# A change to a kernel

A Trainium2 kernel in raw Bass. Each change is traced through the code before it is run; then its result is given, and at the end why.

## The inputs

From the reference program:

~~~python
kernel_name = 'mk_seq_postln_d1_jaxref_r8_f17f9a'
_drawn_inputs = setup_inputs
def setup_inputs(seed: int=0):
    np.random.seed(seed)
    _w = jnp.asarray
    def _L0_attn_setup():
        import jax, jax.numpy as jnp
        import numpy as np
        H, KV, HD, HID = (32, 8, 128, 512)
        THETA, FACTOR, HI_FF, LO_FF, ORIG_MAX = (500000.0, 8.0, 4.0, 1.0, 1024)
        def _llama3_inv_freq():
            inv = 1.0 / THETA ** (np.arange(0, HD, 2, dtype=np.float64) / HD)
            wavelen = 2.0 * np.pi / inv
            low_wl = ORIG_MAX / LO_FF
            high_wl = ORIG_MAX / HI_FF
            smooth = (ORIG_MAX / wavelen - LO_FF) / (HI_FF - LO_FF)
            scaled = np.where(wavelen > low_wl, inv / FACTOR, inv)
            mid = (wavelen <= low_wl) & (wavelen >= high_wl)
            scaled = np.where(mid, (1 - smooth) * inv / FACTOR + smooth * inv, scaled)
            return scaled.astype(np.float32)
        def _rope_cos_sin(T):
            inv = _llama3_inv_freq()
            pos = np.arange(T, dtype=np.float32)
            freqs = pos[:, None] * inv[None, :]
            emb = np.concatenate([freqs, freqs], axis=-1)
            return (jnp.asarray(np.cos(emb)), jnp.asarray(np.sin(emb)))
        def _rotate_half(x):
            x1, x2 = jnp.split(x, 2, axis=-1)
            return jnp.concatenate([-x2, x1], axis=-1)
        key = jax.random.key(seed)
        ks = jax.random.split(key, 5)
        s = 1.0 / np.sqrt(HID)
        return {'x': jax.random.normal(ks[0], (1, 256, HID), jnp.float32), 'wq': jax.random.normal(ks[1], (HID, H * HD), jnp.float32) * s, 'wk': jax.random.normal(ks[2], (HID, KV * HD), jnp.float32) * s, 'wv': jax.random.normal(ks[3], (HID, KV * HD), jnp.float32) * s, 'wo': jax.random.normal(ks[4], (H * HD, HID), jnp.float32) * s}
    _L0_attn_in = _L0_attn_setup()
    def _L0_ffn_setup():
        import jax, jax.numpy as jnp
        import numpy as np
        RMS_EPS = 1e-05
        key = jax.random.key(seed)
        k1, k2, k3, k4 = jax.random.split(key, 4)
        B, S, H, I = (1, 256, 512, 1792)
        x = jax.random.normal(k1, (B, S, H), dtype=jnp.float32)
        ln_w = jnp.ones((H,), dtype=jnp.float32)
        gate_w = jax.random.normal(k2, (I, H), dtype=jnp.float32) * 0.02
        up_w = jax.random.normal(k3, (I, H), dtype=jnp.float32) * 0.02
        down_w = jax.random.normal(k4, (H, I), dtype=jnp.float32) * 0.02
        return {'x': x, 'ln_w': ln_w, 'gate_w': gate_w, 'up_w': up_w, 'down_w': down_w}
    _L0_ffn_in = _L0_ffn_setup()
    _d = {'L0_attn_x': _L0_attn_in['x'], 'L0_attn_wq': _L0_attn_in['wq'], 'L0_attn_wk': _L0_attn_in['wk'], 'L0_attn_wv': _L0_attn_in['wv'], 'L0_attn_wo': _L0_attn_in['wo'], 'L0_ffn_ln_w': _L0_ffn_in['ln_w'], 'L0_ffn_gate_w': _L0_ffn_in['gate_w'], 'L0_ffn_up_w': _L0_ffn_in['up_w'], 'L0_ffn_down_w': _L0_ffn_in['down_w']}
    _x0 = _d['L0_attn_x']
    _d['L0_attn_x'] = jax.random.normal(jax.random.fold_in(jax.random.key(seed), 1), (1, 1024, 512), dtype=_x0.dtype)
    del _x0
    return _d
def setup_inputs(seed=0):
    import zlib
    import numpy as np
    out = dict(_drawn_inputs(seed))
    spreads = {'L0_ffn_ln_w': (1.0, 0.2)}
    factors = {}
    for name, (base, spread) in spreads.items():
        noise = np.random.default_rng([zlib.crc32(name.encode()), seed]).standard_normal(out[name].shape)
        drawn = base * np.exp(spread * noise) if base else spread * noise
        out[name] = jnp.asarray(drawn.astype(out[name].dtype))
    for name, factor in factors.items():
        out[name] = (out[name] * factor).astype(out[name].dtype)
    return out
~~~

## The kernel

This version passes the check below. Parts that the changes do not touch are left out, as marked.

~~~python
from contextlib import ExitStack
import concourse.bass as bass
from concourse import mybir
F32 = mybir.dt.float32
F32R = mybir.dt.float32r
BF16 = mybir.dt.bfloat16
ALU = mybir.AluOpType
ACT = mybir.ActivationFunctionType
AX = mybir.AxisListType
P = 128
HEADS, KV_HEADS, HD = 32, 8, 128
T, HID, INTER = 1024, 512, 1792
REP = HEADS // KV_HEADS
NT = T // P
NC = HID // P
HALF = T // 2
HT = NT // 2
GROUPS = KV_HEADS
PAIRS = INTER // (2 * P)
LN_EPS = 1e-5
RMS_EPS = 1e-5
MASKED = -3.0e38
class Tally:
# ... lines 24 to 32 stand in the diff
    }
    def __init__(self):
        self.n = dict.fromkeys(self.PER, 0)
        self.marks = {}
# ... lines 37 to 41 left out
    def mark(self, name, kind):
        self.marks[name] = (kind, self.n[kind])
    def marked(self, name):
        return self.at(*self.marks[name])
    def add(self, kind, count=1):
        self.n[kind] += count
    def enter(self, group):
        self.group = group
    def leave(self, iterations):
        self.group = 0
        for kind, per in self.PER.items():
# ... lines 53 to 76 stand in the diff
    width = P * (i + 1)
    if width <= 512:
        return [(0, 0, width)]
    return [(0, 0, width // 2), (512, width // 2, width // 2)]
def layer_kernel(nc, x, wq, wk, wv, wo, ln_w, gate_w, up_w, down_w, cos_t, sin_t, out):
# ... lines 82 to 88 left out
    with ExitStack() as ctx:
        def sb(name, shape, dt=F32):
            return ctx.enter_context(nc.sbuf_tensor(name, [P] + shape, dt))
        def sem(name):
            return ctx.enter_context(nc.semaphore(name))
        y = sb("y", [NT, HID])
        xT_hi, xT_lo = sb("xT_hi", [NC, T], F32R), sb("xT_lo", [NC, T], F32R)
        PT_hi, PT_lo = sb("PT_hi", [12, HALF], F32R), sb("PT_lo", [12, HALF], F32R)
        Q_hi, Q_lo = sb("Q_hi", [2, T], F32R), sb("Q_lo", [2, T], F32R)
        K_hi, K_lo = sb("K_hi", [2, T], F32R), sb("K_lo", [2, T], F32R)
        V_hi, V_lo = sb("V_hi", [NT, HD], F32R), sb("V_lo", [NT, HD], F32R)
        O_hi, O_lo = sb("O_hi", [T], F32R), sb("O_lo", [T], F32R)
        V_stage = sb("V_stage", [T])
        cos_sb, sin_sb = sb("cos_sb", [T]), sb("sin_sb", [T])
        wq_raw, wq_hi, wq_lo = sb("wq_raw", [NC, HD]), sb("wq_hi", [NC, HD], F32R), sb("wq_lo", [NC, HD], F32R)
# ... lines 104 to 110 stand in the diff
        neg_max = sb("neg_max", [4])
        row_sum, row_rcp = sb("row_sum", [2, NT]), sb("row_rcp", [2, NT])
        ln_w_sb = sb("ln_w_sb", [NC])
# ... lines 114 to 116 left out
        eps_ln, eps_rms = sb("eps_ln", [1]), sb("eps_rms", [1])
        def part(tensor, at, shape):
# ... lines 119 to 121 left out
        gT = [part(t, 0, (NC, 2 * P)) for t in (PT_hi, PT_lo)]
        uT = [part(t, NC * 2 * P, (NC, 2 * P)) for t in (PT_hi, PT_lo)]
# ... lines 124 to 130 stand in the diff
        ACC = ctx.enter_context(nc.psum_tensor("ACC", [P, 2, HALF], F32))
        xbank = [[S[:, c // 2, (c % 2) * HALF:(c % 2 + 1) * HALF] for c in range(NC)],
                 [TP[:, 0], TP[:, 1], ACC[:, 0], ACC[:, 1]]]
        def pt_views(dst, i, u, bank):
            blocks = min(4, i + 1 - 4 * u)
            row = (0 if i < HT else HT) + 4 * u
            col = (i % HT) * P
            return dst[:, row:row + blocks, col:col + P], TP[:, bank, 0:blocks * P].rearrange("p (a b) -> p a b", b=P)
        x_in, table_in, ln_w_in = [sem("x_in0"), sem("x_in1")], sem("table_in"), sem("ln_w_in")
        wq_in, wkv_in, wo_in = sem("wq_in"), sem("wkv_in"), sem("wo_in")
        gate_in, up_in, down_in = sem("gate_in"), sem("up_in"), sem("down_in")
        const_done = sem("const_done")
        w_hi_done = sem("w_hi_done")
        wq_done, wkv_done, wo_done = sem("wq_done"), sem("wkv_done"), sem("wo_done")
        xt_done, xt_hi_done, xt_lo_done = sem("xt_done"), sem("xt_hi_done"), sem("xt_lo_done")
        score_done = sem("score_done")
        max_done = sem("max_done")
        exp_done = sem("exp_done")
# ... lines 149 to 157 stand in the diff
        rcp_done = sem("rcp_done")
        stats_done = sem("stats_done")
        var_done = sem("var_done")
        std_done = sem("std_done")
        inv_done = sem("inv_done")
        ln_done = sem("ln_done")
        sq_done = sem("sq_done")
        nx_done = sem("nx_done")
# ... lines 166 to 170 left out
        out_ready, out_done = sem("out_ready"), sem("out_done")
        eps_done = sem("eps_done")
        block = ctx.enter_context(nc.Block())
        @block.sync
        def _(sp):
            for half in range(2):
                rows = slice(half * HT, (half + 1) * HT)
                sp.dma_start(y[:, rows, :], x_v[:, rows, :]).then_inc(x_in[half], 16)
                if half == 0:
                    sp.dma_start(wq_raw[:], wq_v[:, :, 0:HD]).then_inc(wq_in, 16)
                    sp.dma_start(wkv_raw[:], wk_v[:, :, 0:HD]).then_inc(wkv_in, 16)
            sp.dma_start(cos_sb[:], cos_t).then_inc(table_in, 16)
            sp.dma_start(sin_sb[:], sin_t).then_inc(table_in, 16)
            sp.wait_ge(wkv_done, 1)
            sp.dma_start(wkv_raw[:], wv_v[:, :, 0:HD]).then_inc(wkv_in, 16)
            with nc.allow_non_contiguous_dma(reason="512 words, once"):
                sp.dma_start(ln_w_sb[:], ln_w_v).then_inc(ln_w_in, 16)
            sp.dma_start(wo_raw[:], wo[0:HD, :]).then_inc(wo_in, 16)
            sp.dma_start(gate_raw[:], gate_w[0:2 * P, :].rearrange("(a p) k -> p a k", p=P)).then_inc(gate_in, 16)
            sp.dma_start(up_raw[:], up_w[0:2 * P, :].rearrange("(a p) k -> p a k", p=P)).then_inc(up_in, 16)
            def load_wq(h):
                sp.wait_ge(wq_done, h)
                sp.dma_start(wq_raw[:], wq_v[:, :, bass.ds(h * HD, HD)]).then_inc(wq_in, 16)
# ... lines 194 to 232 left out
        def _(pool):
# ... lines 234 to 244 left out
            def split(kind, raw, hi, lo, arrived, done):
# ... lines 246 to 248 left out
                nc.gpsimd.tensor_tensor(lo, raw, hi.bitcast(F32), ALU.subtract).then_inc(done, 1)
# ... lines 250 to 254 left out
            def split_wkv():
                split("wkv", flat(wkv_raw), flat(wkv_hi), flat(wkv_lo), wkv_in, wkv_done)
# ... lines 257 to 310 stand in the diff
            with pool.Fori(0, GROUPS - 1) as g:
                n.enter(g)
                k_slot = pool.snap((g + 1) % 2)
# ... lines 314 to 328 left out
        def _(act_e):
            n = Tally()
            def exponent(j, i):
# ... lines 332 to 335 left out
                if width > 512:
                    src = S[:, slot].rearrange("p (a b) -> p a b", a=2)[:, :, 0:width // 2]
                    dst = dst.rearrange("p (a b) -> p a b", a=2)
# ... lines 339 to 341 left out
            def tp_high(i):
                for u in range(tp_banks(i)):
                    act_e.wait_ge(tp_done, n["pt"] + 1)
# ... lines 345 to 379 stand in the diff
                    nc.scalar.activation(xT_hi[:, c, half * HALF:(half + 1) * HALF], banks[c], ACT.Copy,
# ... lines 381 to 389 stand in the diff
            with act_e.Fori(0, GROUPS - 1) as g:
                n.enter(g)
                k_slot = act_e.snap((g + 1) % 2)
                for j, i in LOOP_STEPS:
                    step(j, i, k_slot)
# ... lines 395 to 401 stand in the diff
                act_e.wait_ge(var_done, (half + 1) * HT)
                cols = slice(half * HT, (half + 1) * HT)
                deviation(cols, mean_var[:, cols, 1], eps_ln, 1.0)
            def rms_deviation(half):
                for t in range(half * HT, (half + 1) * HT):
                    act_e.wait_ge(ln_done, t + 1)
                    if t >= 2:
                        act_e.wait_ge(sq_done, t - 1)
# ... lines 410 to 422 left out
            def activation(p, u):
                half, i2 = divmod(u, 2)
                act_e.wait_ge(gu_done, p * 4 + (u + 1))
                nc.scalar.activation(rope_c[:, u % 2], S[:, u % 2, 0:HALF], ACT.Silu).then_inc(silu_done, 1)
                act_e.wait_ge(prod_done, p * 4 + (u + 1))
                nc.scalar.activation(act[0][:, i2, half * HALF:(half + 1) * HALF], rope_s[:, u % 2], ACT.Copy).then_inc(act_hi_done, 1)
            def pair(p, last=False):
                for u in range(4):
                    activation(p, u)
                    if u in (1, 2):
# ... lines 433 to 439 stand in the diff
            rms_deviation(0)
            gate_up_high(2, tp_base)
# ... lines 442 to 460 left out
        def _(dve):
# ... lines 462 to 474 left out
            def tp_low(i):
                for u in range(tp_banks(i)):
                    dve.wait_ge(tp_hi_done, n["pt"] + 1)
                    hi, src = pt_views(PT_hi, i, u, n.n["pt"] % 2)
# ... lines 479 to 542 stand in the diff
            with dve.Fori(0, GROUPS - 1) as g:
                n.enter(g)
# ... lines 545 to 559 left out
            def product(p, u, first=False):
                dve.wait_ge(silu_done, p * 4 + (u + 1))
                if u >= 2 or not first:
                    dve.wait_ge(act_lo_done, p * 4 + (u - 1))
# ... lines 564 to 571 stand in the diff
                    if u in (1, 2):
                        down_low(u - 1, p * 6 + (tp_base + 4))
                for t in range(NT):
                    down_add(p, t)
# ... lines 576 to 582 stand in the diff
                nc.vector.bn_aggr(mean_var[:, t, :], stats[:, t, :]).then_inc(var_done, 1)
            def inverses(turn, cols):
                dve.wait_ge(std_done, turn)
                nc.vector.reciprocal(inv_spread[:, cols], spread[:, cols]).then_inc(inv_done, 1)
# ... lines 587 to 592 left out
            def xT_low(half):
                for c in range(NC):
                    dve.wait_ge(xt_hi_done, (2 + half) * NC + c + 1)
                    cols = slice(half * HALF, (half + 1) * HALF)
                    nc.vector.scalar_tensor_tensor(out=xT_lo[:, c, cols], in0=xbank[half][c], scalar=ln_w_sb[:, c:c + 1],
                                                   in1=xT_hi[:, c, cols].bitcast(F32), op0=ALU.mult,
                                                   op1=ALU.subtract).then_inc(xt_lo_done, 1)
# ... lines 600 to 624 stand in the diff
            inverses(4, cols[1])
            for t in tiles[1]:
# ... lines 627 to 643 left out
            def finish(t):
                inverses(5 + t, slice(t, t + 1))
# ... lines 646 to 652 stand in the diff
        @block.tensor
        def _(pe):
            n = Tally()
            def product(dst, a, b, start, stop):
                nc.tensor.matmul(dst, a[0], b[0], start=start, stop=False)
                nc.tensor.matmul(dst, a[0], b[1], start=False, stop=False)
                return nc.tensor.matmul(dst, a[1], b[0], start=False, stop=stop)
# ... lines 660 to 677 left out
            def transposes(i, tile):
                pe.wait_ge(exp_done, n.at("tile", tile + 1))
                for u in range(tp_banks(i)):
                    bank = n.n["pt"] % 2
                    if n.n["pt"] >= 2:
                        pe.wait_ge(tp_lo_done, n["pt"] - 1)
                    for b in range(4 * u, min(4 * u + 4, i + 1)):
                        last = nc.tensor.transpose(TP[:, bank, (b % 4) * P:(b % 4 + 1) * P],
                                                   probs[:, tile % 2, b * P:(b + 1) * P], ident[:])
# ... lines 687 to 753 stand in the diff
                        last = nc.tensor.transpose(banks[c][:, t * P:(t + 1) * P],
                                                   src(half * HT + t)[:, c * P:(c + 1) * P], ident[:])
                    last.then_inc(xt_done, 1)
            pe.wait_ge(const_done, 7)
            for half in range(2):
# ... lines 759 to 768 stand in the diff
            with pe.Fori(0, GROUPS - 1) as g:
                n.enter(g)
# ... lines 771 to 792 left out
            def gate_up(p, u, first=False):
# ... lines 794 to 796 left out
                cols, rows = slice(half * HALF, (half + 1) * HALF), slice(i2 * P, (i2 + 1) * P)
                for bank, w in enumerate((gT, uT)):
                    for c in range(NC):
                        last = product(S[:, u % 2, bank * HALF:(bank + 1) * HALF], [a[:, c, rows] for a in w],
                                       [a[:, c, cols] for a in (xT_hi, xT_lo)], c == 0, c == NC - 1)
                last.then_inc(gu_done, 1)
# ... lines 803 to 814 stand in the diff
                    down(p, t)
                    if t < 4 and not last:
                        gate_up_transposes(p + 1, t, p * 6 + (tp_base + 6))
            def pair(p, last=False):
                pe.wait_ge(tp_lo_done, p * 6 + (tp_base + 4))
                for u in range(4):
                    gate_up(p, u)
# ... lines 822 to 842 stand in the diff
            down_transposes(0, 0, tp_base + 4)
# ... lines 844 to 867 left out
def kernel(**inputs):
# ... lines 869 to 877 left out
    for name, a in arrays.items():
        args.append(nc.dram_tensor(name, a.shape, mybir.dt.from_np(a.dtype), kind="ExternalInput").ap())
    args.append(nc.dram_tensor("out_0_dram", (1, T, HID), F32, kind="ExternalOutput").ap())
# ... lines 881 to 883 left out
~~~

## The check

Each version is built for the chip and then run in the instruction-level simulator with its race detector on. The run must end, and the outputs must be finite and agree with the reference within bounds. A version can fail by a data race, a semaphore race, a deadlock, NaN or inf, wrong values, a read of memory that it has not written, or a refusal by the build. The simulator fills memory that was never written with NaN and refuses most reads of bytes that still belong to an earlier tile.

## Change 1, to the kernel above

~~~diff
--- before.py
+++ after.py
@@ -24,9 +24,11 @@
     PER = {
         "tile": REP * NT,
         "pt": REP * 12,
-        "unit": REP * 13 + 2,
+        "x": REP * 4 + 6,
+        "copy": REP * 2 + 4,
+        "split": REP * 2 + 2,
+        "y": REP * NT,
         "rope": REP * 2 + 2,
-        "ohi": REP * 2 + 2,
         "recip": REP * 2,
         "wq": REP, "wo": REP, "wkv": 2,
         "stats": 0,
@@ -53,24 +55,37 @@
             self.n[kind] += per * (iterations - 1)
         for name, (kind, local) in self.marks.items():
             self.marks[name] = (kind, local + self.PER[kind] * (iterations - 1))
+def products(kind, half):
+    return {"pv": HT * (half + 1), "vt": HT}.get(kind, NC)
 def extras(j, i, last=False):
-    if i == 0 and j == REP:
-        return [("v", 1)]
-    if i == 1 and j > 0:
-        return [("pv", 1)]
-    if i in (2, 4) and not (last and j == REP - 1):
-        return [("q", i // 4)]
-    if i == 3 and j % REP == 0:
-        return [("vt", 0), ("vt", 1)]
-    if i == 5 and not last and 1 <= j < REP:
-        return [("k", 0), ("k", 1), ("v", 0)][j - 1:j]
+    if i < 2 and j > 0:
+        return [("pv", 1, i * HT, (i + 1) * HT)]
+    if i == 2 and not (last and j == REP - 1):
+        return [("q", 0, 0, NC)]
+    if i in (3, 4) and not (last and j == REP - 1):
+        return [("q", 1, (i - 3) * NC // 2, (i - 2) * NC // 2)]
+    if i in (5, 6) and j % REP == 0:
+        return [("vt", i - 5, 0, HT)]
+    if i in (5, 6) and j < REP - 1 and not last:
+        return [("k", j - 1, (i - 5) * NC // 2, (i - 4) * NC // 2)]
+    if i in (5, 6) and not last:
+        return [("v", i - 5, 0, NC)]
     if i == 7:
-        return [("pv", 0)]
+        return [("pv", 0, 0, HT)]
     return []
+def finished(j, i, last=False):
+    return [(kind, half) for kind, half, _, end in extras(j, i, last) if end == products(kind, half)]
+def ropes(j, i, ago, last=False):
+    j, i = divmod(j * NT + i - ago, NT)
+    return [(j, kind, half) for kind, half in (finished(j, i, last) if j >= 0 else []) if kind in "qk"]
+def rope_count(j, i, steps, last=False):
+    return sum(len(ropes(j, i, ago, last)) for ago in range(1, steps + 1))
 FIRST_HEAD = [(0, i) for i in range(NT)]
 LOOP_STEPS = [(j, i) for j in range(1, REP + 1) for i in range(NT)]
 LAST_STEPS = [(j, i) for j in range(1, REP) for i in range(NT)]
-TAIL = [("y", 0), ("pv", 1)] + [("y", t) for t in range(1, NT)]
+START = [("q", 0), ("k", 0), ("k", 1), ("v", 0), ("v", 1), ("q", 1)]
+def y_bank(t, tail=False):
+    return t % 2 if tail and t >= 2 else 1
 def tp_banks(i):
     return i // 4 + 1
 def score_chunks(i):
@@ -104,7 +119,7 @@
         wkv_raw, wkv_hi, wkv_lo = sb("wkv_raw", [NC, HD]), sb("wkv_hi", [NC, HD], F32R), sb("wkv_lo", [NC, HD], F32R)
         wo_raw, wo_hi, wo_lo = sb("wo_raw", [HID]), sb("wo_hi", [2, HID], F32R), sb("wo_lo", [2, HID], F32R)
         probs = sb("probs", [2, T])
-        rope_c, rope_s, rope_sum = sb("rope_c", [2, HALF]), sb("rope_s", [2, HALF]), sb("rope_sum", [2, HALF])
+        qk_raw, rope_c, rope_s = sb("qk_raw", [2, HALF]), sb("rope_c", [2, HALF]), sb("rope_s", [2, HALF])
         gate_raw, up_raw = sb("gate_raw", [2, HID]), sb("up_raw", [2, HID])
         ident = sb("ident", [P])
         ident_bf, mask_bf = sb("ident_bf", [P], BF16), sb("mask_bf", [P], BF16)
@@ -124,7 +139,7 @@
         dT = [part(t, NC * 4 * P, (2, HID)) for t in (PT_hi, PT_lo)]
         act = [part(t, NC * 4 * P + 2 * HID, (2, T)) for t in (PT_hi, PT_lo)]
         nx = [b[:, k * HID:(k + 1) * HID] for b in (cos_sb, sin_sb) for k in range(2)]
-        nx += [rope_sum[:, 0], rope_sum[:, 1]] + [w[:].rearrange("p a b -> p (a b)") for w in (wq_raw, wkv_raw)]
+        nx += [qk_raw[:, 0], qk_raw[:, 1]] + [w[:].rearrange("p a b -> p (a b)") for w in (wq_raw, wkv_raw)]
         down_raw = part(probs, 0, (NC, 2 * P))
         S = ctx.enter_context(nc.psum_tensor("S", [P, 2, T], F32))
         TP = ctx.enter_context(nc.psum_tensor("TP", [P, 2, HALF], F32))
@@ -149,9 +164,14 @@
         tp_done = sem("tp_done")
         tp_hi_done = sem("tp_hi_done")
         tp_lo_done = sem("tp_lo_done")
-        unit_done = sem("unit_done")
-        unit_free = sem("unit_free")
-        unit_hi_done = sem("unit_hi_done")
+        x_done = sem("x_done")
+        copy_done = sem("copy_done")
+        split_hi_done = sem("split_hi_done")
+        split_done = sem("split_done")
+        y_done = sem("y_done")
+        y_free = sem("y_free")
+        rope_c_done = sem("rope_c_done")
+        rope_s_done = sem("rope_s_done")
         rope_sum_done = sem("rope_sum_done")
         rope_hi_done = sem("rope_hi_done")
         rope_lo_done = sem("rope_lo_done")
@@ -257,54 +277,66 @@
             def split_wo():
                 slot = n.n["wo"] % 2
                 split("wo", wo_raw[:], wo_hi[:, slot], wo_lo[:, slot], wo_in, wo_done)
-            def rope_add():
-                r = n.n["rope"] % 2
-                pool.wait_ge(unit_free, n["unit"] + 1)
+            def rope_cos(half):
+                r, cols = n.n["rope"] % 2, slice(half * HALF, (half + 1) * HALF)
+                pool.wait_ge(copy_done, n["copy"] + 1)
                 if n.n["rope"] >= 2:
                     pool.wait_ge(rope_lo_done, n["rope"] - 1)
-                nc.gpsimd.tensor_tensor(rope_sum[:, r], rope_c[:, r], rope_s[:, r], ALU.add).then_inc(rope_sum_done, 1)
+                nc.gpsimd.tensor_tensor(rope_c[:, r], qk_raw[:, r], cos_sb[:, cols], ALU.mult).then_inc(rope_c_done, 1)
                 n.add("rope")
-            def rope_low(hi, lo):
-                r = (n.n["rope"] - 1) % 2
-                pool.wait_ge(rope_hi_done, n["rope"])
-                nc.gpsimd.tensor_tensor(lo, rope_sum[:, r], hi.bitcast(F32), ALU.subtract).then_inc(rope_lo_done, 1)
+            def rope_add(ago=0):
+                r = (n.n["rope"] - 1 - ago) % 2
+                pool.wait_ge(rope_c_done, n["rope"] - ago)
+                pool.wait_ge(rope_s_done, (n["rope"] - ago) * 2)
+                nc.gpsimd.tensor_tensor(rope_c[:, r], rope_c[:, r], rope_s[:, r], ALU.add).then_inc(rope_sum_done, 1)
+            def rope_low(hi, lo, ago=0):
+                r = (n.n["rope"] - 1 - ago) % 2
+                pool.wait_ge(rope_hi_done, n["rope"] - ago)
+                nc.gpsimd.tensor_tensor(lo, rope_c[:, r], hi.bitcast(F32), ALU.subtract).then_inc(rope_lo_done, 1)
             def half_of(a, slot, half):
                 return a[:, slot, half * HALF:(half + 1) * HALF]
             def k_half(a, slot, half):
                 return a[:, bass.ds(slot, 1), half * HALF:(half + 1) * HALF].rearrange("p a b -> p (a b)")
+            def qk_halves(j, kind, half, k_slot):
+                if kind == "q":
+                    return [half_of(a, (j + 1) % 2, half) for a in (Q_hi, Q_lo)]
+                return [k_half(a, k_slot, half) for a in (K_hi, K_lo)]
             def step(j, i, k_slot, last=False):
-                before = n["unit"]
+                for _ in ropes(j, i, 2, last):
+                    rope_add(rope_count(j, i, 1, last))
+                for which in ropes(j, i, 3, last):
+                    rope_low(*qk_halves(*which, k_slot), rope_count(j, i, 2, last))
                 if i == 3:
-                    pool.wait_ge(unit_done, before)
+                    if j > 0:
+                        pool.wait_ge(y_done, n["y"])
                     split_wo()
                 if i == 5 and not (last and j >= REP - 2):
-                    pool.wait_ge(unit_done, before)
+                    pool.wait_ge(x_done, n["x"])
                     split_wq()
                 if i == 1 and not last and j in (1, 3):
-                    pool.wait_ge(unit_done, before)
+                    pool.wait_ge(x_done, n["x"])
                     split_wkv()
-                for kind, a in extras(j, i, last):
+                for kind, half in finished(j, i, last):
                     if kind in "qk":
+                        rope_cos(half)
+                    n.add("copy", kind in "qkv")
+                    n.add("x")
+                n.add("y", j > 0)
+            def start(units):
+                for kind, half in units:
+                    if kind in "qk":
+                        rope_cos(half)
                         rope_add()
-                    if kind == "q":
-                        rope_low(half_of(Q_hi, (j + 1) % 2, a), half_of(Q_lo, (j + 1) % 2, a))
-                    if kind == "k":
-                        rope_low(k_half(K_hi, k_slot, a), k_half(K_lo, k_slot, a))
-                    n.add("unit")
-                n.add("unit", j > 0)
+                        rope_low(*[half_of(a, 0, half) for a in ((Q_hi, Q_lo) if kind == "q" else (K_hi, K_lo))])
+                    n.add("copy")
+                    n.add("x")
             split_wq()
             split_wkv()
-            for hi, lo, half in ((Q_hi, Q_lo, 0), (K_hi, K_lo, 0), (K_hi, K_lo, 1)):
-                rope_add()
-                rope_low(half_of(hi, 0, half), half_of(lo, 0, half))
-                n.add("unit")
-            pool.wait_ge(unit_done, 3)
+            start(START[:3])
+            pool.wait_ge(x_done, 3)
             split_wkv()
-            n.add("unit", 2)
-            rope_add()
-            rope_low(half_of(Q_hi, 0, 1), half_of(Q_lo, 0, 1))
-            n.add("unit")
-            pool.wait_ge(unit_done, 6)
+            start(START[3:])
+            pool.wait_ge(x_done, 6)
             split_wq()
             for j, i in FIRST_HEAD:
                 step(j, i, 0)
@@ -345,35 +377,37 @@
                     dst, src = pt_views(PT_hi, i, u, n.n["pt"] % 2)
                     nc.scalar.activation(dst, src, ACT.Copy).then_inc(tp_hi_done, 1)
                     n.add("pt")
-            def rope_high(hi):
-                act_e.wait_ge(rope_sum_done, n["rope"] + 1)
-                nc.scalar.activation(hi, rope_sum[:, n.n["rope"] % 2], ACT.Copy).then_inc(rope_hi_done, 1)
-                n.add("rope")
-            def unit_high(dst):
-                act_e.wait_ge(unit_done, n["unit"] + 1)
-                nc.scalar.activation(dst, ACC[:, n.n["unit"] % 2], ACT.Copy).then_inc(unit_hi_done, 1)
-            pending = []
-            def flush():
-                while pending:
-                    rope_high(pending.pop(0))
-            def extra_high(j, ex, k_slot):
-                for kind, a in ex:
-                    if kind == "pv":
-                        unit_high(O_hi[:, a * HALF:(a + 1) * HALF])
-                    if kind == "vt":
-                        unit_high(V_hi[:, a * HT:(a + 1) * HT, :].rearrange("p a b -> p (a b)"))
-                    if kind == "q":
-                        pending.append(Q_hi[:, (j + 1) % 2, a * HALF:(a + 1) * HALF])
-                    if kind == "k":
-                        pending.append(K_hi[:, bass.ds(k_slot, 1), a * HALF:(a + 1) * HALF].rearrange("p a b -> p (a b)"))
-                    n.add("unit")
+            def rope_high(hi, ago=0):
+                act_e.wait_ge(rope_sum_done, n["rope"] - ago)
+                nc.scalar.activation(hi, rope_c[:, (n.n["rope"] - 1 - ago) % 2], ACT.Copy).then_inc(rope_hi_done, 1)
+            def copy_out(kind, half, bank=0):
+                act_e.wait_ge(x_done, n["x"] + 1)
+                dst = qk_raw[:, n.n["rope"] % 2] if kind in "qk" else V_stage[:, half * HALF:(half + 1) * HALF]
+                if kind in "qk" and n.n["rope"] >= 2:
+                    act_e.wait_ge(rope_sum_done, n["rope"] - 1)
+                nc.scalar.activation(dst, ACC[:, bank], ACT.Copy).then_inc(copy_done, 1)
+                n.add("rope", kind in "qk")
+                n.add("x")
+            def split_high(kind, half):
+                act_e.wait_ge(x_done, n["x"] + 1)
+                dst = O_hi[:, half * HALF:(half + 1) * HALF] if kind == "pv" else \
+                    V_hi[:, half * HT:(half + 1) * HT, :].rearrange("p a b -> p (a b)")
+                nc.scalar.activation(dst, ACC[:, 0], ACT.Copy).then_inc(split_hi_done, 1)
+                n.add("x")
             def step(j, i, k_slot, last=False):
                 if not (last and (j, i) == LAST_STEPS[-1]):
                     exponent(j + (i + 1) // NT, (i + 1) % NT)
-                flush()
-                extra_high(j, extras(j, i, last), k_slot)
+                for kind, half in finished(j, i, last):
+                    if kind in "qkv":
+                        copy_out(kind, half)
+                    else:
+                        split_high(kind, half)
                 tp_high(i)
-                n.add("unit", j > 0)
+                for head, kind, half in ropes(j, i, 2, last):
+                    cols = slice(half * HALF, (half + 1) * HALF)
+                    hi = Q_hi[:, (head + 1) % 2, cols] if kind == "q" else \
+                        K_hi[:, bass.ds(k_slot, 1), cols].rearrange("p a b -> p (a b)")
+                    rope_high(hi, rope_count(j, i, 1, last) + len(ropes(j, i, 0, last)))
             def xT_high(half, count, banks, scale=False):
                 for c in range(NC):
                     act_e.wait_ge(xt_done, count + c + 1)
@@ -381,9 +415,10 @@
                                          scale=ln_w_sb[:, c:c + 1] if scale else 1.0).then_inc(xt_hi_done, 1)
             xT_high(0, 0, xbank[1])
             xT_high(1, NC, xbank[0])
-            for hi, half in ((Q_hi, 0), (K_hi, 0), (K_hi, 1), (Q_hi, 1)):
-                rope_high(hi[:, 0, half * HALF:(half + 1) * HALF])
-            n.add("unit", 6)
+            for u, (kind, half) in enumerate(START):
+                copy_out(kind, half, u % 2)
+                if kind in "qk":
+                    rope_high((Q_hi if kind == "q" else K_hi)[:, 0, half * HALF:(half + 1) * HALF])
             exponent(0, 0)
             for j, i in FIRST_HEAD:
                 step(j, i, 0)
@@ -395,7 +430,7 @@
             n.leave(GROUPS - 1)
             for j, i in LAST_STEPS:
                 step(j, i, 0, last=True)
-            extra_high(REP, TAIL, 0)
+            split_high("pv", 1)
             def deviation(cols, squares, eps, scale):
                 nc.scalar.activation(spread[:, cols], squares, ACT.Sqrt, bias=eps[:], scale=scale).then_inc(std_done, 1)
             def layer_deviation(half):
@@ -433,7 +468,7 @@
                         down_high(u - 1, p * 6 + (tp_base + 4))
                 for k in range(0 if last else 4):
                     gate_up_high(k, p * 6 + (tp_base + 6))
-            act_e.wait_ge(eps_done, 2)
+            act_e.wait_ge(eps_done, 1)
             layer_deviation(0)
             gate_up_high(0, tp_base)
             gate_up_high(1, tp_base)
@@ -479,64 +514,61 @@
                     lo, _ = pt_views(PT_lo, i, u, n.n["pt"] % 2)
                     nc.vector.tensor_tensor(lo, src, hi.bitcast(F32), ALU.subtract).then_inc(tp_lo_done, 1)
                     n.add("pt")
-            def rope(half):
-                bank, r = n.n["unit"] % 2, n.n["rope"] % 2
-                cols = slice(half * HALF, (half + 1) * HALF)
-                dve.wait_ge(unit_done, n["unit"] + 1)
-                if n.n["rope"] >= 2:
-                    dve.wait_ge(rope_sum_done, n["rope"] - 1)
-                nc.vector.tensor_tensor(rope_c[:, r], ACC[:, bank], cos_sb[:, cols], ALU.mult)
-                h = HD // 2
-                nc.vector.tensor_tensor(rope_s[0:h, r], ACC[h:P, bank], sin_sb[h:P, cols], ALU.mult)
-                nc.vector.tensor_tensor(rope_s[h:P, r], ACC[0:h, bank], sin_sb[0:h, cols], ALU.mult).then_inc(unit_free, 1)
-                n.add("rope")
-                n.add("unit")
-            def unit_low(hi, lo):
-                dve.wait_ge(unit_hi_done, n["ohi"] + 1)
-                nc.vector.tensor_tensor(lo, ACC[:, n.n["unit"] % 2], hi.bitcast(F32), ALU.subtract).then_inc(unit_free, 1)
-                n.add("ohi")
-                n.add("unit")
+            def rope_sin(part, half):
+                r, cols, h = (n.n["rope"] - 1) % 2, slice(half * HALF, (half + 1) * HALF), HD // 2
+                src, dst = (slice(h, P), slice(0, h)) if part == 0 else (slice(0, h), slice(h, P))
+                if part == 0:
+                    dve.wait_ge(copy_done, n["copy"])
+                nc.vector.tensor_tensor(rope_s[dst, r], qk_raw[src, r], sin_sb[src, cols], ALU.mult).then_inc(rope_s_done, 1)
+            def copied(kind):
+                n.add("copy")
+                n.add("rope", kind in "qk")
+            def split_low(kind, half, head):
+                dve.wait_ge(split_hi_done, n["split"] + 1)
+                hi, lo = [a[:, half * HALF:(half + 1) * HALF] for a in (O_hi, O_lo)] if kind == "pv" else \
+                    [a[:, half * HT:(half + 1) * HT, :].rearrange("p a b -> p (a b)") for a in (V_hi, V_lo)]
+                nc.vector.tensor_tensor(lo, ACC[:, 0], hi.bitcast(F32), ALU.subtract).then_inc(split_done, 1)
+                n.add("split")
+                if kind == "pv":
+                    reciprocals(head, half)
             def reciprocals(head, half):
                 rows = slice(half * HT, (half + 1) * HT)
                 nc.vector.reciprocal(row_rcp[:, head % 2, rows], row_sum[:, head % 2, rows]).then_inc(rcp_done, 1)
                 n.add("recip")
-            def extra(ex, head=0):
-                for kind, a in ex:
-                    if kind in "qk":
-                        rope(a)
-                    if kind == "v":
-                        dve.wait_ge(unit_done, n["unit"] + 1)
-                        nc.vector.tensor_copy(V_stage[:, a * HALF:(a + 1) * HALF], ACC[:, n.n["unit"] % 2]).then_inc(unit_free, 1)
-                        n.add("unit")
-                    if kind == "vt":
-                        tiles = slice(a * HT, (a + 1) * HT)
-                        unit_low(V_hi[:, tiles, :].rearrange("p a b -> p (a b)"), V_lo[:, tiles, :].rearrange("p a b -> p (a b)"))
-                    if kind == "pv":
-                        unit_low(O_hi[:, a * HALF:(a + 1) * HALF], O_lo[:, a * HALF:(a + 1) * HALF])
-                        reciprocals(head, a)
-                    if kind == "y":
-                        dve.wait_ge(unit_done, n["unit"] + 1)
-                        dve.wait_ge(rcp_done, n["recip"])
-                        nc.vector.scalar_tensor_tensor(out=y[:, a, :], in0=ACC[:, n.n["unit"] % 2],
-                                                       scalar=row_rcp[:, head % 2, a:a + 1], in1=y[:, a, :],
-                                                       op0=ALU.mult, op1=ALU.add).then_inc(unit_free, 1)
-                        n.add("unit")
+            def add_rows(t, head, tail=False):
+                dve.wait_ge(y_done, n["y"] + 1)
+                dve.wait_ge(rcp_done, n["recip"])
+                nc.vector.scalar_tensor_tensor(out=y[:, t, :], in0=ACC[:, y_bank(t, tail)],
+                                               scalar=row_rcp[:, head % 2, t:t + 1], in1=y[:, t, :],
+                                               op0=ALU.mult, op1=ALU.add).then_inc(y_free, 1)
+                n.add("y")
             def step(j, i, last=False):
                 if not (last and (j, i) == LAST_STEPS[-1]):
                     maximum((i + 1) % NT)
-                extra(extras(j, i, last), j if i == 7 else j - 1)
+                for kind, half in finished(j, i, last):
+                    if kind in "qkv":
+                        copied(kind)
+                    else:
+                        split_low(kind, half, j - half)
                 tp_low(i)
                 if j > 0:
-                    extra([("y", i)], j - 1)
+                    add_rows(i, j - 1)
+                for ago in (1, 0):
+                    for _, _, half in ropes(j, i, ago, last):
+                        rope_sin(ago, half)
             nc.vector.memset(eps_ln[:], LN_EPS).then_inc(eps_done, 1)
-            nc.vector.memset(eps_rms[:], RMS_EPS).then_inc(eps_done, 1)
             for half in range(2):
                 for c in range(NC):
                     dve.wait_ge(xt_hi_done, half * NC + c + 1)
                     cols = slice(half * HALF, (half + 1) * HALF)
                     nc.vector.tensor_tensor(xT_lo[:, c, cols], xbank[1 - half][c], xT_hi[:, c, cols].bitcast(F32), ALU.subtract).then_inc(xt_lo_done, 1)
             dve.wait_ge(table_in, 32)
-            extra([("q", 0), ("k", 0), ("k", 1), ("v", 0), ("v", 1), ("q", 1)])
+            for kind, half in START:
+                copied(kind)
+                if kind in "qk":
+                    rope_sin(0, half)
+                    rope_sin(1, half)
+            nc.vector.memset(eps_rms[:], RMS_EPS).then_inc(y_free, 1)
             maximum(0)
             for j, i in FIRST_HEAD:
                 step(j, i)
@@ -564,8 +596,8 @@
                 nc.vector.tensor_tensor(rope_s[:, u % 2], S[:, u % 2, HALF:2 * HALF], rope_c[:, u % 2],
                                         ALU.mult).then_inc(prod_done, 1)
             def down_add(p, t):
-                dve.wait_ge(unit_done, p * NT + (unit_base + t + 1))
-                nc.vector.tensor_tensor(y[:, t, :], ACC[:, (unit_base + t) % 2], y[:, t, :], ALU.add).then_inc(unit_free, 1)
+                dve.wait_ge(y_done, p * NT + (y_base + t + 1))
+                nc.vector.tensor_tensor(y[:, t, :], ACC[:, t % 2], y[:, t, :], ALU.add).then_inc(y_free, 1)
             def pair(p):
                 for u in range(4):
                     product(p, u)
@@ -576,7 +608,7 @@
                     if t < 4:
                         gate_up_low(t, p * 6 + (tp_base + 6))
             def variances(t, rows_done):
-                dve.wait_ge(unit_free, rows_done)
+                dve.wait_ge(y_free, rows_done + 1)
                 nc.vector.bn_stats(stats[:, t, :], y[:, t, :]).then_inc(stats_done, 1)
                 n.add("stats")
                 dve.wait_ge(stats_done, n["stats"])
@@ -600,25 +632,30 @@
             tiles = [range(HT), range(HT, NT)]
             cols = [slice(0, HT), slice(HT, NT)]
             dve.wait_ge(ln_w_in, 16)
-            extra(TAIL[:2 + HT - 1], REP - 1)
+            add_rows(0, REP - 1, tail=True)
+            split_low("pv", 1, REP - 1)
+            for t in range(1, HT):
+                add_rows(t, REP - 1, tail=True)
             for t in tiles[0]:
-                variances(t, n["unit"])
+                variances(t, n["y"])
             inverses(1, cols[0])
             for t in tiles[0]:
                 layer_norm(t).then_inc(ln_done, 1)
             gate_up_low(0, tp_base)
             gate_up_low(1, tp_base)
-            extra([("y", 4), ("y", 5)], REP - 1)
+            for t in (4, 5):
+                add_rows(t, REP - 1, tail=True)
             inverses(2, cols[0])
             for t in tiles[0]:
                 rms_norm(t)
             gate_up_low(2, tp_base)
             gate_up_low(3, tp_base)
-            extra([("y", 6), ("y", 7)], REP - 1)
-            unit_base = n["unit"]
+            for t in (6, 7):
+                add_rows(t, REP - 1, tail=True)
+            y_base = n["y"]
             xT_low(0)
             for t in tiles[1]:
-                variances(t, unit_base)
+                variances(t, y_base)
             inverses(3, cols[1])
             for t in tiles[1]:
                 layer_norm(t).then_inc(ln_done, 1)
@@ -646,7 +683,7 @@
                 layer_norm(t).then_inc(out_ready, 1)
             for t in range(NT):
                 down_add(PAIRS - 1, t)
-                variances(t, unit_base + (PAIRS - 1) * NT + t + 1)
+                variances(t, y_base + (PAIRS - 1) * NT + t + 1)
                 if t >= 1:
                     finish(t - 1)
             finish(NT - 1)
@@ -687,67 +724,67 @@
                     last.then_inc(tp_done, 1)
                     n.add("pt")
                 n.mark(("pt", i), "pt")
-            def unit():
-                if n.n["unit"] >= 2:
-                    pe.wait_ge(unit_free, n["unit"] - 1)
-                bank = ACC[:, n.n["unit"] % 2]
-                n.add("unit")
-                return bank
-            def project(w, half):
-                acc = unit()
-                cols = slice(half * HALF, (half + 1) * HALF)
-                for c in range(NC):
-                    last = product(acc, [a[:, c, :] for a in w], [a[:, c, cols] for a in (xT_hi, xT_lo)],
-                                   c == 0, c == NC - 1)
-                last.then_inc(unit_done, 1)
-            def extra(ex):
-                for kind, a in ex:
+            def other(kind, half, begin, end, bank=0):
+                acc, count = ACC[:, bank], products(kind, half)
+                if begin == 0 and ("bank", bank) in n.marks:
+                    pe.wait_ge(copy_done if n.marks["bank", bank][0] == "copy" else split_done, n.marked(("bank", bank)))
+                if begin == 0 and kind in "qkv":
                     if kind == "q":
                         pe.wait_ge(wq_done, n["wq"] + 1)
-                        project((wq_hi, wq_lo), a)
-                        n.add("rope")
-                        n.mark(("q", a), "rope")
-                        n.add("wq", a)
-                    if kind in "kv":
+                    else:
                         pe.wait_ge(wkv_done, n["wkv"] + 1)
-                        project((wkv_hi, wkv_lo), a)
-                        n.add("rope", kind == "k")
-                        n.add("wkv", a)
+                if begin == 0 and kind == "pv":
+                    pe.wait_ge(tp_lo_done, n.marked(("pt", HT * (half + 1) - 1)))
+                for k in range(begin, end):
+                    if kind in "qkv":
+                        w = (wq_hi, wq_lo) if kind == "q" else (wkv_hi, wkv_lo)
+                        cols = slice(half * HALF, (half + 1) * HALF)
+                        last = product(acc, [a[:, k, :] for a in w], [a[:, k, cols] for a in (xT_hi, xT_lo)],
+                                       k == 0, k == count - 1)
                     if kind == "vt":
-                        acc = unit()
-                        for b in range(HT):
-                            key = (a * HT + b) * P
-                            last = nc.tensor.transpose(acc[:, b * P:(b + 1) * P], V_stage[:, key:key + P], ident[:])
-                        last.then_inc(unit_done, 1)
+                        key = (half * HT + k) * P
+                        last = nc.tensor.transpose(acc[:, k * P:(k + 1) * P], V_stage[:, key:key + P], ident[:])
                     if kind == "pv":
-                        pe.wait_ge(tp_lo_done, n.marked(("pt", HT * (a + 1) - 1)))
-                        acc = unit()
-                        keys = HT * (a + 1)
-                        for k in range(keys):
-                            skip = max(0, k - HT * a) * P
-                            row = HT * a + k
-                            last = product(acc[:, skip:HALF], [v[:, k, :] for v in (V_hi, V_lo)],
-                                           [p[:, row, skip:HALF] for p in (PT_hi, PT_lo)], k == 0, k == keys - 1)
-                        last.then_inc(unit_done, 1)
-                        n.mark(("pv", a), "unit")
-                    if kind == "y":
-                        if a % HT == 0:
-                            pe.wait_ge(unit_free, n.marked(("pv", a // HT)))
-                        pe.wait_ge(wo_done, n["wo"] + 1)
-                        acc = unit()
-                        cols = slice(a * P, (a + 1) * P)
-                        slot = n.n["wo"] % 2
-                        product(acc, (O_hi[:, cols], O_lo[:, cols]), (wo_hi[:, slot], wo_lo[:, slot]), True, True).then_inc(unit_done, 1)
-                        n.add("wo", a == NT - 1)
+                        skip = max(0, k - HT * half) * P
+                        row = HT * half + k
+                        last = product(acc[:, skip:HALF], [v[:, k, :] for v in (V_hi, V_lo)],
+                                       [p[:, row, skip:HALF] for p in (PT_hi, PT_lo)], k == 0, k == count - 1)
+                if end < count:
+                    return
+                last.then_inc(x_done, 1)
+                released = "copy" if kind in "qkv" else "split"
+                n.add(released)
+                n.mark(("bank", bank), released)
+                if kind == "pv":
+                    n.mark((kind, half), released)
+                if kind in "qk":
+                    n.add("rope")
+                    n.mark((kind, half), "rope")
+                if half == 1 and kind in "qkv":
+                    n.add("wq" if kind == "q" else "wkv")
+            def rows(t, tail=False):
+                if t % HT == 0:
+                    pe.wait_ge(split_done, n.marked(("pv", t // HT)))
+                pe.wait_ge(wo_done, n["wo"] + 1)
+                bank = y_bank(t, tail)
+                if tail and t == 2:
+                    pe.wait_ge(split_done, n.marked(("pv", 1)))
+                else:
+                    pe.wait_ge(y_free, n["y"] + (0 if tail and t > 2 else 1))
+                cols, slot = slice(t * P, (t + 1) * P), n.n["wo"] % 2
+                product(ACC[:, bank], (O_hi[:, cols], O_lo[:, cols]), (wo_hi[:, slot], wo_lo[:, slot]), True, True).then_inc(y_done, 1)
+                n.add("y")
+                n.add("wo", t == NT - 1)
             def step(j, i, slots, last=False):
                 tile = n.n["tile"] - 1
                 if not (last and (j, i) == LAST_STEPS[-1]):
                     following = j + (i + 1) // NT
                     scores(following, (i + 1) % NT, slots[following // REP])
-                extra(extras(j, i, last))
+                for part in extras(j, i, last):
+                    other(*part)
                 transposes(i, tile)
                 if j > 0:
-                    extra([("y", i)])
+                    rows(i)
             def transpose_rows(src, half, banks):
                 for c in range(NC):
                     for t in range(HT):
@@ -759,10 +796,11 @@
                 pe.wait_ge(x_in[half], 16)
                 transpose_rows(lambda t: y[:, t, :], half, xbank[1 - half])
             pe.wait_ge(xt_lo_done, NC)
-            extra([("q", 0), ("k", 0)])
-            n.mark(("q", 0), "rope")
-            pe.wait_ge(xt_lo_done, 2 * NC)
-            extra([("k", 1), ("v", 0), ("v", 1), ("q", 1)])
+            for u, (kind, half) in enumerate(START):
+                if u == 2:
+                    n.mark(("q", 0), "rope")
+                    pe.wait_ge(xt_lo_done, 2 * NC)
+                other(kind, half, 0, NC, bank=u % 2)
             scores(0, 0, 0)
             for j, i in FIRST_HEAD:
                 step(j, i, (0, 0))
@@ -803,12 +841,12 @@
             def down(p, t):
                 if t % HT == 0:
                     pe.wait_ge(act_lo_done, p * 4 + (2 + t // HT * 2))
-                pe.wait_ge(unit_free, p * NT + (unit_base + t - 1))
+                pe.wait_ge(y_free, p * NT + (y_base + t))
                 cols = slice(t * P, (t + 1) * P)
                 for i2 in range(2):
-                    last = product(ACC[:, (unit_base + t) % 2], [a[:, i2, cols] for a in act], [a[:, i2, :] for a in dT],
+                    last = product(ACC[:, t % 2], [a[:, i2, cols] for a in act], [a[:, i2, :] for a in dT],
                                    i2 == 0, i2 == 1)
-                last.then_inc(unit_done, 1)
+                last.then_inc(y_done, 1)
             def downs(p, last=False):
                 pe.wait_ge(tp_lo_done, p * 6 + (tp_base + 6))
                 for t in range(NT):
@@ -822,21 +860,26 @@
                     if u in (1, 2):
                         down_transposes(p, u - 1, p * 6 + (tp_base + 4))
                 downs(p, last)
-            extra(TAIL[:2 + HT - 1])
+            rows(0, tail=True)
+            other("pv", 1, 0, NT)
+            for t in range(1, HT):
+                rows(t, tail=True)
             gate_up_transposes(0, 0, tp_base)
             gate_up_transposes(0, 1, tp_base)
-            extra([("y", 4), ("y", 5)])
+            for t in (4, 5):
+                rows(t, tail=True)
             gate_up_transposes(0, 2, tp_base)
             gate_up_transposes(0, 3, tp_base)
-            extra([("y", 6), ("y", 7)])
-            unit_base = n["unit"]
+            for t in (6, 7):
+                rows(t, tail=True)
+            y_base = n["y"]
             pe.wait_ge(nx_done, HT)
             transpose_rows(lambda t: nx[t], 0, xbank[0])
             pe.wait_ge(xt_lo_done, 3 * NC)
             pe.wait_ge(tp_lo_done, tp_base + 4)
             gate_up(0, 0, first=True)
             pe.wait_ge(nx_done, NT)
-            pe.wait_ge(unit_free, unit_base)
+            pe.wait_ge(y_free, y_base + 1)
             transpose_rows(lambda t: nx[t], 1, xbank[1])
             gate_up(0, 1, first=True)
             pe.wait_ge(xt_lo_done, 4 * NC)
~~~

### Trace

1. The hunks in order.
 - Tally `PER`: "unit" and "ohi" become "x", "copy", "split", "y".
 - `extras`: work is cut into pieces with begin and end. `finished`, `ropes`, `START` and `y_bank` are new.
 - SBUF: `rope_sum` goes and `qk_raw` of the same shape comes. `nx` uses `qk_raw`.
 - Semaphores: `x_done`, `copy_done`, `split_hi_done`, `split_done`, `y_done`, `y_free`, `rope_c_done`, `rope_s_done`.
 - Pool: new `rope_cos`, in-place `rope_add`, `rope_low`, and new waits before the weight splits.
 - ACT: `copy_out`, `split_high`, `rope_high` with `ago`, and `eps_done` waited to 1.
 - DVE: `rope_sin`, `split_low`, `add_rows`; `eps_rms` memset moved and increments `y_free`.
 - PE: `other` in ACC bank 0 (START alternates), `rows` in bank 1, tail alternating, `down` on bank `t % 2`.

2. Counts per group of four heads. Finished x: pv 8, q 8, k 2, v 2, vt 2 = 22 = `REP*4+6`. Copies 8+4 = 12 = `REP*2+4`. Splits 8+2 = 10. Rows 32. All match `PER`.

3. Does ACC bank 0 get overwritten early? START puts q0,k0,k1,v0,v1,q1 in banks 0,1,0,1,0,1. k1 waits `copy_done` 1, v0 waits 2, v1 waits 3, q1 waits 4. Head 0's q0 waits 5. In the loop each piece with `begin == 0` waits on the mark of the previous occupant, and both the pre-loop and the in-loop end leave pv 0 of kind "split" there. Closed by `n.marked(("bank", bank))`.

4. Bank 1: the first `rows` waits `y_free` for 0+1, which only the `eps_rms` memset gives. It stands on DVE after `rope_sin` for q1, which waited `copy_done` 6, so q1's bank 1 has been read. Middle row y waits y+1, so every earlier row is freed. Tail: t=2 takes bank 0 after pv 1's split; t=3 waits base+3, that is the memset and rows 0 to 2 in number (rows 0,1 and all before). `down` t=0 waits `y_base`, so tail row 6 in bank 0 is freed. Closed.

5. Is a split accumulation disturbed? pv 1 runs k=0..3 at i=0 and 4..7 at i=1; between them PE writes TP, S and ACC bank 1, other banks. The PSUM page of the Trainium skill ties the `first_mm` clearing to the 2 KiB bank written, so bank 0's partial sum stays. PT rows 4..11 are rewritten only from tile 4 on, after `tp_done` from later PE work.

6. Rope slots. Ropes finish at i=2, 4 and, for j=1,2, at 6, never in neighbouring steps, so DVE's `(n.n["rope"] - 1) % 2` for the part one step late is right. Pool adds two steps later with `rope_count(...,1)` = 0 and lows three steps later; for q0 at i=5 the count over two steps is 1 (q1), giving the right slot. ACT at i=4 has `ago` 1 after copying q1, also right. `qk_raw` and `rope_s` reuse is gated by ACT's `rope_sum_done` wait of rope count minus 1. `rope_c` reuse is gated by `rope_lo_done`. The i=6 rope of k crosses into the next j, never out of the group.

7. Weight reuse: `split_wq` at i=5 follows `x_done` including q1 of i=4. `split_wo` at j>0 follows `y_done` through row 2. `split_wkv` at j=1 and 3 follows v and k1. `V_stage` is read by vt after the bank wait on a later copy. These close.

8. New reads per engine: Pool's `rope_cos` executes `tensor_tensor(rope_c[:, r], qk_raw[:, r], cos_sb[:, cols], ALU.mult)`. Operands are SBUF, legal for GpSimd. Who writes `cos_sb` and what orders it? SP issues `sp.dma_start(cos_sb[:], cos_t).then_inc(table_in, 16)`, after both x loads, wq and wk. The old reader was DVE, behind `dve.wait_ge(table_in, 32)`. That wait is still on DVE, ahead of `rope_sin`.

9. Does anything bring `table_in` to Pool before its first `rope_cos`? In START's q0, `rope_cos(0)` waits `copy_done` 1; rope count 0, so there is no `rope_lo_done` wait. `copy_done` 1 comes from ACT's `copy_out`, which waits `x_done` 1. PE's q0 waits `wq_done` 1 and `xt_lo_done` NC = 4. DVE's increments of `xt_lo_done` stand before its `table_in` wait. ACT's xT copies wait on PE transposes, which wait `x_in[0]`, `x_in[1]` and `const_done`. Pool's own `split_wq` and `split_wkv` wait `wq_in` and `wkv_in`. No link reaches `table_in`.

10. Might the DMA order close it? `cos_sb` is issued after x half 1 on the same queue, and PE has waited `x_in[1]`. The DMA page states that completion is not FIFO per issuing engine; besides, the cos load is later than everything waited on.

11. Might the left-out Pool lines hold the wait? The unchanged lines 234 to 248 belong to code in which Pool read neither table: its old printed rope work took only `rope_c`, `rope_s`, `rope_sum` and the `hi` halves. No printed line waits on `table_in` except DVE's. Nothing printed orders the access.

12. Later ropes: Pool's `rope_add` for q0 waits `rope_s_done` 2 from DVE, which has waited `table_in` 32, so k0 onwards is ordered. Only the first `rope_cos`, over columns 0 to 511, is exposed, and it is exposed on every run.

13. Remaining reads: `eps_rms` reaches ACT through `ln_done`, later on DVE than the memset. `nx` rewrites `cos_sb` and `qk_raw` after Pool's last read, ordered through `rope_lo_done` to PE's scores. No cyclic wait appears in START: Pool's V split needs `x_done` 3 only, and PE's v0 needs that split.

14. Forecast: banks, slots and counts hold. The table load into `cos_sb` and Pool's first `rope_cos` read are unordered, a DMA write against an engine read, which the race detector would report first, whatever values arrive.

Verdict before the run: it fails with a data race (chance of passing: 7 in 100).

### Result

The version failed with a data race.

~~~text
RaceCondition: Single-core race (core 0)
READ(cos_sb) without proper synchronization with prior op WRITE(cos_sb) that updates table_in to 16, but this READ only waited on table_in >= 0. The prior op is SDMA packets on HWDGE queue of SP (qSPDynamicHW) engines 0,1,2,3,4,5,6,7,8,9,10,11,12,13,14,15 (#4 on engine 0).
Prior Instruction I-56 :  SP DMACopy out=[dt.float32@cos_sb_set:[[1024, 128], [1, 1024]]] in=[dt.float32@in_cos_dram_set:[[1024, 128], [1, 1024]]] queue=qSPDynamicHW mode=Copy oob_is_err=True cce_op=AluOpType.bypass single_packet=False ant_dge_precooked=True  update:S[table_in]+=16
Current Instruction I-250 :  PL TensorTensor wait:S[copy_done]>=1 out=[dt.float32@rope_c_set:[[1024, 128], [1, 512]]] in=[dt.float32@qk_raw_set:[[1024, 128], [1, 512]], dt.float32@cos_sb_set:[[1024, 128], [1, 512]]] op=AluOpType.mult  update:S[rope_c_done]++1
~~~

## Trying a fix

Step 9 found it: I-250 is Pool's first `rope_cos`, waiting only `copy_done` 1, while I-56 writes `cos_sb` and raises `table_in` by 16. Pool needs its own wait before START; 32, because both table loads share the semaphore and 16 could mix their increments.

~~~diff
--- before.py
+++ after.py
@@ -333,4 +333,5 @@
             split_wq()
             split_wkv()
+            pool.wait_ge(table_in, 32)
             start(START[:3])
             pool.wait_ge(x_done, 3)
~~~

Pool now reaches every `rope_cos` after both table loads have landed, and DVE keeps its own wait for `sin_sb`. SP issues both loads before it waits on `wkv_done`, so the new wait closes no cycle, and it changes no count. The remaining risk is a second race or a wrong slot in the redistributed rope work or the bank marks across the loop; the printed counts recheck clean, so a pass is likely. Chance of passing: 85 in 100.

The patched version passed the check.

The passing run confirms that the wait for 32 orders Pool's cosine reads after the table load, without deadlock; the patched version was not run on a chip. It cures the fault. What it gives up: Pool's first cosine product can no longer overlap the sine load, which it does not read. The printed code shows no other table read on Pool to mend.

## Why change 1 failed

The rule is from the Trainium skill's DMA page: only a load's full completion count says that its data has landed, and completion is not FIFO per issuing engine. Before the change, DVE alone did the rope products with both tables, behind its `dve.wait_ge(table_in, 32)`; Pool inherited a product but not that wait. A chip could therefore read stale `cos_sb`; not run.

The trace in hindsight. The forecast before the first run was right, and by the real cause. Steps 8 and 9 decided it: the read moved to Pool, and no link brings `table_in` there.

Step 4 is false in "the memset and rows 0 to 2 in number": a wait of base+3 is the memset, the base rows, and tail rows 0 and 1, as its own parenthesis has it. Bank 1's last user, row 1, is still covered.

Step 11 rested on left-out Pool lines; `table_in >= 0` in the message settles it. Step 13's ordering of the `nx` rewrite through "PE's scores" also rested on left-out lines. Its "needs `x_done` 3 only" is too narrow: on Pool the V split also stands behind `start(START[:3])`, whose rope work waits on `copy_done`, `rope_s_done` and `rope_hi_done` for q0, k0 and k1. None of these needs v0, so the finding of no cycle holds. The patched version leaves those places alone, and its pass raised no objection in the simulator to them or to the bank, slot and count findings of steps 2 to 7.

To carry over. When arithmetic on a DMA-loaded table moves to another engine, check that the new engine, before its first read, waits on that load's semaphore or on something that follows such a wait. If two loads share the semaphore, check that the count cannot be met by a mix of them.
